# A change to a kernel

A Trainium2 kernel in Tile for eight cores. Each change is traced through the code before it is run; then its result is given, and at the end why.

## The inputs

From the reference program:

~~~python
kernel_name = 'mk_recurrent_d1_jaxref_r8_056844'
~~~

The reference program's inputs, by name, type and shape, before any split over the cores:

~~~text
L0_attn_x: bfloat16 [1, 2048, 128]
L0_attn_Wq: bfloat16 [128, 1024]
L0_attn_Wk: bfloat16 [128, 1024]
L0_attn_Wv: bfloat16 [128, 1024]
L0_attn_Wo: bfloat16 [1024, 128]
L0_attn_W_feat: bfloat16 [64, 128]
L0_ffn_Wr1: bfloat16 [128, 32]
L0_ffn_br1: bfloat16 [32]
L0_ffn_Wr2: bfloat16 [32, 8]
L0_ffn_br2: bfloat16 [8]
L0_ffn_Ws1: bfloat16 [128, 512]
L0_ffn_bs1: bfloat16 [512]
L0_ffn_Ws2: bfloat16 [512, 128]
L0_ffn_bs2: bfloat16 [128]
L0_ffn_We1: bfloat16 [8, 128, 512]
L0_ffn_be1: bfloat16 [8, 512]
L0_ffn_We2: bfloat16 [8, 512, 128]
L0_ffn_be2: bfloat16 [8, 128]
~~~

## The kernel

This version passes the check below.

~~~python
import ml_dtypes
import numpy as np
import concourse.bass as bass
import concourse.tile as tile
from concourse import mybir
F32 = mybir.dt.float32
BF16 = mybir.dt.bfloat16
ACT = mybir.ActivationFunctionType
ALU = mybir.AluOpType
AX = mybir.AxisListType
C8 = ("core_a", "core_b", "hbm")
def input_shard_spec():
    return {
        "L0_attn_x": (None, C8, None),
        "L0_attn_Wq": (None, C8),
        "L0_attn_Wk": (None, C8),
        "L0_attn_Wv": (None, C8),
    }
SCHEDULE = """
K0.b0 K0c.V K1.b1 V0.b2 K2.b0 K1c.A K3.b1 K0s.V K1s.V V0c.A A0.big K3c.V K2c.A B0.big A0x.A K2s.G
B0x.A Q2.b0 R0.b2 Q3.b1 K3s.V R0c.V H0 H0e.V Q3c.V A1.big Q2c.A H1 R1.b2 H1e.V V1.b1 Q0.b0 A1x.A H2
R1c.V V1c.V B1.big P1.G A2.big H2e.V Q2s.V Q0c.A P2.G H3 Q3s.G H3e.V B1x.A R2.b0 A2x.A V2.b1 H4
B2.big Q0s.V R2c.V H4e.V H5 V2c.V Ra.V Rb.V B2x.A P6.G H5e.V Rx.A C0.big Rc.V Q1.b1 Q1c.V P4.G H6
Q1s.G H6e.V C2.big C0x.A V3.b2 Rd.V H7 A3.big C2x.A Re.V B3.big Rf.V H7e.V Ry.A H8 S00.b1 V3c.V Rg.V
Rh.V A3x.A B3x.A H8e.V Ri.V P3.G Rj.V S21.b0 H9 C3.big C3x.A H9e.V S00m.V C1.big H10 S21m.V R3.b2
S01.b1 H10e.V C1x.A R3c.V S01m.V H11 S30.b0 S30m.V H11e.A G8.b2 LD.A H12 S10.b1 G8a.V P5.G F1.big
S10m.V S20.b0 S11.b2 S31.b1 F1x.A F2.big F3.big H12e.A S20m.V S31m.V S11m.V G0.b1 H13 G0a.V F2x.A
Y30.b2 H13e.A G1.b0 Y30d.V F3x.A F4.big Y30r.V Y30u.V G2.b1 G1a.V Y20.b2 G2a.V H14 Y20d.V Y20r.V
Y20u.V F4x.A G3.b0 G3a.V F5.big F5x.A G4.b1 Y10.b2 H14e.A G4a.V Y01.b0 F6.big Y01d.V G5.b1 F6x.A
P7.G F7.big Y10d.V Y01r.V Y10r.V Y10u.V Y01u.V Y31.b0 G5a.V Y00.b2 Y31d.V Y31r.V G6.b1 Y00d.V Y31u.V
F7x.A Y00r.V G7.b0 G6a.V Y00u.V Y21.b1 G7a.V Y11.b2 Y21d.V Y11d.V T3.b0 Y21r.V Y21u.V Y11r.V Y11u.V
gs.A T3c.A T2.b1 T2c.A T0.b0 T1.b2 T1c.A T0c.V XX WO.b0 END.V
"""
class InOrder:
    def __init__(self, tc, eng):
        self.tc, self.eng = tc, eng
    def __getattr__(self, name):
        fn = getattr(self.eng, name)
        def call(*args, **kwargs):
            return self.tc.keep_in_program_order(fn(*args, **kwargs))
        return call
def kernel(tc, ins, outs):
    nc = tc.nc
    pe, act_e, dve, pool = (InOrder(tc, e) for e in (nc.tensor, nc.scalar, nc.vector, nc.gpsimd))
    out = outs[0]
    x_in = ins["L0_attn_x"]
    groups = [list(range(8))]
    HD, NF, P, D = 64, 128, 128, 128
    V1 = HD + 1
    NC = 16
    zrow = nc.inline_tensor(np.zeros((1, 9, 512), ml_dtypes.bfloat16), name="zero_row")
    with tc.sbuf_pool(name="const", bufs=1) as cp, \
         tc.sbuf_pool(name="work", bufs=1) as wp, \
         tc.psum_pool(name="psum", bufs=1) as pp:
        def big(name="big"):
            return pp.tile([P, 2, 512], F32, name=name, tag="big", bufs=2)
        def small(shape, dt=F32, tag="b0"):
            return pp.tile(shape, dt, name=tag, tag=tag, bufs=1)
        xt = cp.tile([P, 2, D], BF16, name="xt")
        wq = cp.tile([P, P], BF16, name="wq")
        wk = cp.tile([P, P], BF16, name="wk")
        wv = cp.tile([P, P], BF16, name="wv")
        wf = cp.tile([P, NF], BF16, name="wf")
        w1 = cp.tile([P, 9, 512], BF16, name="w1")
        wl = cp.tile([P, 9, 512], BF16, name="wl")
        w1f = cp.tile([P, 9, 512], BF16, name="w1f")
        w2 = cp.tile([P, 9, 4, D], BF16, name="w2")
        wr1 = cp.tile([P, 32], BF16, name="wr1")
        br1b = cp.tile([32, 1], BF16, name="br1b")
        wr2b = cp.tile([33, 8], BF16, name="wr2b")
        b2 = cp.tile([9, D], BF16, name="b2")
        wo = cp.tile([P, 8, D], BF16, name="wo")
        We1 = ins["L0_ffn_We1"].rearrange("e c i -> c e i")
        We2 = ins["L0_ffn_We2"].rearrange("e (p j) c -> p e j c", j=4)
        def bcast(ap2d):
            return ap2d.broadcast_to([P] + list(ap2d.shape[1:]))
        Ws1 = ins["L0_ffn_Ws1"].rearrange("c (o i) -> c o i", o=1)
        def load_w1(eng, lo, hi):
            src = Ws1 if lo == 8 else We1[:, lo:hi, :]
            eng.dma_start(out=w1[1:P, lo:hi, :], in_=src[1:P])
            eng.dma_start(out=wl[1:P, lo:hi, :], in_=src[0:1].broadcast_to([P - 1, hi - lo, 512]))
        nc.sync.dma_start(out=xt[:], in_=x_in[0].rearrange("(p t) d -> p t d", t=2))
        load_w1(nc.scalar, 8, 9)
        nc.sync.dma_start(out=wl[0:1, :, :], in_=zrow[:, :, :])
        nc.sync.dma_start(out=w1[0:1, 8, :], in_=ins["L0_ffn_bs1"].rearrange("(o i) -> o i", o=1))
        nc.sync.dma_start(out=w1[0:1, 0:8, :], in_=ins["L0_ffn_be1"].rearrange("(o e) i -> o e i", o=1))
        load_w1(nc.sync, 0, 1)
        nc.sync.dma_start(out=wk[:], in_=ins["L0_attn_Wk"][:, :])
        nc.sync.dma_start(out=wq[:], in_=ins["L0_attn_Wq"][:, :])
        nc.sync.dma_start(out=wf[0:64, :], in_=ins["L0_attn_W_feat"][:, :])
        nc.sync.dma_start(out=wf[64:128, :], in_=ins["L0_attn_W_feat"][:, :])
        nc.sync.dma_start(out=wv[:], in_=ins["L0_attn_Wv"][:, :])
        nc.sync.dma_start(out=wr1[:], in_=ins["L0_ffn_Wr1"][:, :])
        nc.sync.dma_start(out=wr2b[0:32, :], in_=ins["L0_ffn_Wr2"][:, :])
        nc.sync.dma_start(out=wr2b[32:33, :], in_=ins["L0_ffn_br2"].rearrange("(o e) -> o e", o=1))
        nc.sync.dma_start(out=br1b[:], in_=ins["L0_ffn_br1"].rearrange("(p o) -> p o", o=1))
        nc.sync.dma_start(out=b2[0:8, :], in_=ins["L0_ffn_be2"][:, :])
        nc.sync.dma_start(out=b2[8:9, :], in_=ins["L0_ffn_bs2"].rearrange("(o c) -> o c", o=1))
        nc.sync.dma_start(out=w2[:, 8], in_=ins["L0_ffn_Ws2"].rearrange("(p j) c -> p j c", j=4))
        for lo, hi in ((1, 3), (3, 5), (5, 8)):
            load_w1(nc.sync, lo, hi)
        nc.sync.dma_start(out=w2[:, 0:4], in_=We2[:, 0:4])
        nc.sync.dma_start(out=w2[:, 4:8], in_=We2[:, 4:8])
        nc.sync.dma_start(out=wo[:], in_=ins["L0_attn_Wo"].rearrange("(b p) c -> p b c", p=P))
        zz = cp.tile([P, 512], BF16, name="zz")
        dve.memset(zz[:], 0.0)
        warm = big()
        for i in range(8):
            pe.matmul(warm[:, i % 2, :], zz[:, 0:P], zz[:], start=True, stop=True)
        r1 = wp.tile([33, 256], F32, name="r1")
        wt = wp.tile([P, 2, 9], F32, name="wt")
        wtT = wp.tile([9, 256], BF16, name="wtT")
        epst = cp.tile([P, 1], F32, name="epst")
        dve.memset(epst[:], 1e-5)
        neg = cp.tile([P, NF], BF16, name="neg")
        dve.memset(neg[:], -0.5)
        dve.memset(r1[32:33, :], 1.0)
        dve.memset(wt[:, :, 8:9], 1.0)
        wsc = cp.tile([P, 1], F32, name="wsc")
        act_e.activation(wsc[:], epst[:], ACT.Sqrt)
        ones = cp.tile([P, P], F32, name="ones")
        pool.memset(ones[:], 1.0)
        ident = cp.tile([P, P], BF16, name="ident")
        pool.affine_select(out=ident[:], in_=ones[:], compare_op=ALU.is_equal, fill=0.0,
                                base=0, pattern=[[-1, P]], channel_multiplier=1)
        ident_f = cp.tile([P, P], F32, name="ident_f")
        pool.affine_select(out=ident_f[:], in_=ones[:], compare_op=ALU.is_equal, fill=0.0,
                                base=0, pattern=[[-1, P]], channel_multiplier=1)
        cm = cp.tile([P, 4, P], F32, name="cm")
        for i in range(4):
            pool.affine_select(out=cm[:, i, :], in_=ones[:], compare_op=ALU.is_ge, fill=0.0,
                                    base=0, pattern=[[1, P]], channel_multiplier=-1)
        vaug = wp.tile([P, NC, 2, V1], BF16, name="vaug")
        pool.memset(vaug[:, :, :, HD:V1], 1.0 / NF)
        def fold(e, eng):
            eng.tensor_tensor(out=w1f[:, e, :], in0=w1[:, e, :], in1=wl[:, e, :], op=ALU.subtract)
        fold(8, pool)
        xnT = wp.tile([P, 256], BF16, name="xnT")
        xnF = wp.tile([P, 256], BF16, name="xnF")
        xlT = wp.tile([P, 256], BF16, name="xlT")
        xh = wp.tile([P, 2, D], BF16, name="xh")
        xn = wp.tile([P, 2, D], F32, name="xn")
        xl = wp.tile([P, 2, D], BF16, name="xl")
        st = wp.tile([P, 2, 6], F32, name="st")
        mv = wp.tile([P, 2, 2], F32, name="mv")
        rs = wp.tile([P, 2, 1], F32, name="rs")
        for t in range(2):
            dve.bn_stats(out=st[:, t, :], in_=xt[:, t, :])
            dve.bn_aggr(out=mv[:, t, :], in_=st[:, t, :])
        act_e.activation(rs[:], mv[:, :, 1:2], ACT.Sqrt, bias=epst[:])
        dve.reciprocal(rs[:], rs[:])
        tp = small([P, 2, P], BF16)
        for t in range(2):
            dve.tensor_scalar(out=xh[:, t, :], in0=xt[:, t, :], scalar1=mv[:, t, 0:1], scalar2=rs[:, t, :],
                                    op0=ALU.subtract, op1=ALU.mult)
            pe.transpose(tp[:, t, :], xh[:, t, :], ident[:])
        act_e.copy(xnT[:].rearrange("c (p t) -> c t p", t=2), tp[:])
        dve.tensor_copy(xnF[:], xnT[:])
        dve.memset(xnF[0:1, :], 1.0)
        fold(0, dve)
        XA = wp.tile([P, 8, 256], BF16, name="XA")
        XF = XA[:].rearrange("c r s -> c (r s)")
        with tc.collective(replica_groups=groups, shared_outs=[XA[:]], sems=1) as cc:
            (recv,) = cc.sems
            inc = cc.remote_dma_broadcast_einops(XA[:], xnT[:], remote_sem=recv, repeat="R p f -> S p R f")
            cc.wait_inc(recv, inc, acquire=[XA[:]])
        for t in range(2):
            dve.tensor_scalar(out=xn[:, t, :], in0=xt[:, t, :], scalar1=mv[:, t, 0:1], scalar2=rs[:, t, :],
                                    op0=ALU.subtract, op1=ALU.mult)
        dve.tensor_tensor(out=xl[:], in0=xn[:], in1=xh[:], op=ALU.subtract)
        br1f = cp.tile([32, 1], F32, name="br1f")
        pool.tensor_copy(br1f[:], br1b[:])
        wr2f = cp.tile([33, 8], F32, name="wr2f")
        pool.tensor_copy(wr2f[:], wr2b[:])
        facc = wp.tile([P, 2, D], F32, name="facc")
        acts = {}
        tiles = {}
        def ffn1(e):
            ps = tiles["F", e] = big()
            psv = ps[:].rearrange("p a (b n) -> p (a b) n", b=2)
            for j in range(4):
                pe.matmul(psv[:, j, :], w1f[:, e, :].rearrange("p (m j) -> p j m", j=4)[:, j, :], xnF[:], start=True, stop=True)
        def ffn1_act(e):
            ps = tiles.pop(("F", e))
            act = acts[e] = wp.tile([P, 4, 256], BF16, name=f"act{e}")
            act_e.activation(act[:], ps[:].rearrange("p a (b n) -> p (a b) n", b=2), ACT.Silu)
        def ffn2(e, bank):
            act = acts[e]
            po = tiles["G", e] = small([P, 2, D], tag=bank)
            for t in range(2):
                if e == 8:
                    pe.matmul(po[:, t, :], wtT[:, t * P:(t + 1) * P], b2[:], start=True, stop=False)
                for j in range(4):
                    pe.matmul(po[:, t, :], act[:, j, t::2], w2[:, e, j, :], start=(e != 8 and j == 0), stop=(j == 3))
        def ffn2_acc(e):
            po = tiles.pop(("G", e))
            if e == 8:
                dve.tensor_copy(facc[:], po[:])
                return
            for t in range(2):
                dve.scalar_tensor_tensor(out=facc[:, t, :], in0=po[:, t, :], scalar=wt[:, t, e:e + 1], in1=facc[:, t, :], op0=ALU.mult, op1=ALU.add)
        warm = small([P, 256], tag="b1")
        for i in range(6):
            pe.matmul(warm[:], xnT[:, 0:P], xnT[:], start=True, stop=True)
        for e in (8, 0):
            ffn1(e)
            ffn1_act(e)
        def rt(nm, n=8):
            return wp.tile([P, 2, n], F32, name=nm)
        L, m8, dd, ex, pg, ge, us = (rt(n) for n in ("L", "m8", "dd", "ex", "pg", "ge", "us"))
        sm, ss = rt("sm", 1), rt("ss", 1)
        b8 = [P, 2, 8]
        def router(step, bank):
            def pst(shape, dt=F32):
                tiles["R"] = small(shape, dt, tag=bank)
                return tiles["R"]
            if step == "0":
                ps = pst([P, 2, P], BF16)
                for t in range(2):
                    pe.transpose(ps[:, t, :], xl[:, t, :], ident[:])
            elif step == "0c":
                dve.tensor_copy(xlT[:].rearrange("c (p t) -> c t p", t=2), tiles["R"][:])
            elif step == "1":
                ps = pst([32, 256])
                pe.matmul(ps[:], wr1[:], xnT[:], start=True, stop=False)
                pe.matmul(ps[:], wr1[:], xlT[:], start=False, stop=True)
            elif step == "1c":
                dve.tensor_scalar(out=r1[0:32, :], in0=tiles["R"][:], scalar1=br1f[:], scalar2=0.0, op0=ALU.add, op1=ALU.max)
            elif step == "2":
                lg = pst([P, 2, 8])
                for t in range(2):
                    pe.matmul(lg[:, t, :], r1[:, t::2], wr2f[:], start=True, stop=True)
            elif step == "2c":
                dve.tensor_copy(L[:], tiles["R"][:])
            elif step == "a":
                for t in range(2):
                    dve.max(out=m8[:, t, :], in_=L[:, t, :])
            elif step == "b":
                dve.tensor_tensor(out=dd[:], in0=L[:], in1=m8[:, :, 0:1].broadcast_to(b8), op=ALU.subtract)
                dve.tensor_tensor(out=ge[:], in0=L[:], in1=m8[:, :, 1:2].broadcast_to(b8), op=ALU.is_ge)
            elif step == "x":
                act_e.activation(ex[:], dd[:], ACT.Exp)
            elif step == "c":
                dve.reduce_sum(sm[:], ex[:], axis=AX.X)
            elif step == "d":
                dve.reciprocal(sm[:], sm[:])
            elif step == "e":
                dve.tensor_tensor(out=pg[:], in0=ex[:], in1=sm[:].broadcast_to(b8), op=ALU.mult)
            elif step == "f":
                dve.tensor_tensor(out=pg[:], in0=pg[:], in1=sm[:].broadcast_to(b8), op=ALU.subtract)
            elif step == "y":
                act_e.activation(us[:], pg[:], ACT.Exp, scale=0.5)
            elif step == "g":
                dve.tensor_tensor(out=us[:], in0=us[:], in1=ge[:], op=ALU.mult)
            elif step == "h":
                dve.reduce_sum(ss[:], us[:], axis=AX.X)
            elif step == "i":
                dve.reciprocal(ss[:], ss[:])
            elif step == "j":
                dve.tensor_tensor(out=wt[:, :, 0:8], in0=us[:], in1=ss[:].broadcast_to(b8), op=ALU.mult)
            elif step == "3":
                ps = pst([9, 256])
                for t in range(2):
                    pe.transpose(ps[:, t * P:(t + 1) * P], wt[:, t, :], ident_f[:])
            elif step == "3c":
                dve.tensor_copy(wtT[:], tiles["R"][:])
        G4 = 4
        kb = wp.tile([P, G4, 512], BF16, name="kb")
        ks = wp.tile([P, G4, 512], BF16, name="ks")
        qb = wp.tile([P, G4, 512], BF16, name="qb")
        qs = wp.tile([P, G4, 512], BF16, name="qs")
        kp = wp.tile([P, G4, 2, 4, NF], BF16, name="kp")
        kpT = wp.tile([P, G4, 2, 512], BF16, name="kpT")
        qpT = wp.tile([P, G4, 2, 512], BF16, name="qpT")
        sc = wp.tile([P, NC, 2, P], BF16, name="sc")
        Pf = wp.tile([P, NC, 2, V1], BF16, name="Pf")
        yb = wp.tile([P, NC, 2, HD], BF16, name="yb")
        YT = wp.tile([P, 8, 256], BF16, name="YT")
        YTf = YT[:].rearrange("p r s -> p (r s)")
        pS = pp.tile([P, 2, V1], F32, name="pS")
        R = [slice(0, 64), slice(64, 128)]
        dn = wp.tile([P, NC, 2, 1], F32, name="dn")
        yall = wp.tile([P, 8, 256], BF16, name="yall")
        gs = wp.tile([P, 2, D], F32, name="gs")
        res = wp.tile([P, 2, D], BF16, name="res")
        pr = wp.tile([P, 2, D], F32, name="pr")
        engines = {"A": act_e, "V": dve, "G": pool}
        def copy(eng, dst, src, scale=None):
            if eng == "A":
                act_e.copy(dst, src) if scale is None else act_e.mul(dst, src, scale)
            elif scale is None:
                engines[eng].tensor_copy(dst, src)
            else:
                engines[eng].tensor_scalar(out=dst, in0=src, scalar1=scale, scalar2=None, op0=ALU.mult)
        def proj(kind, G, what, arg):
            w, b, s = {"K": (wk, kb, ks), "Q": (wq, qb, qs)}[kind]
            if what == "":
                ps = tiles[kind, G] = small([P, 512], tag=arg)
                pe.matmul(ps[:], w[:], XF[:, G * 512:(G + 1) * 512], start=True, stop=True)
            elif what == "c":
                copy(arg, b[:, G, :], tiles.pop((kind, G))[:])
            else:
                engines[arg].tensor_tensor(out=s[:, G, :], in0=b[:, G, :], in1=b[:, G, :], op=ALU.mult)
        def vproj(G, what, arg):
            if what == "":
                ps = tiles["V", G] = small([P, 4, P], tag=arg)
                for i in range(4):
                    c = 4 * G + i
                    pe.matmul(ps[:, i, :], XF[:, c * P:(c + 1) * P], wv[:], start=True, stop=True)
            else:
                ps = tiles.pop(("V", G))
                copy(arg, vaug[:, 4 * G:4 * G + 4, :, 0:HD], ps[:].rearrange("p i (a e) -> p i a e", a=2), 1.0 / NF)
        def feat_k(G, what):
            if what == "":
                ps = tiles["A", G] = big()
                psv = ps[:].rearrange("p a (i f) -> p a i f", i=4)
                for i in range(4):
                    tk = slice(i * P, (i + 1) * P)
                    for a in range(2):
                        pe.matmul(psv[:, a, i, :], kb[R[a], G, tk], wf[R[a], :], start=True, stop=False)
                    for a in range(2):
                        pe.matmul(psv[:, a, i, :], ks[R[a], G, tk], neg[R[a], :], start=False, stop=True)
            else:
                act_e.activation(kp[:, G], tiles.pop(("A", G))[:].rearrange("p a (i f) -> p a i f", i=4), ACT.Exp)
        def feat_T(kind, G, what):
            b, s, f = {"B": (kb, ks, kpT), "C": (qb, qs, qpT)}[kind]
            if what == "":
                ps = tiles[kind, G] = big()
                for a in range(2):
                    pe.matmul(ps[:, a, :], wf[R[a], :], b[R[a], G, :], start=True, stop=False)
                for a in range(2):
                    pe.matmul(ps[:, a, :], neg[R[a], :], s[R[a], G, :], start=False, stop=True)
            else:
                act_e.activation(f[:, G], tiles.pop((kind, G))[:], ACT.Exp)
        def scores(G, h, what, arg):
            if what == "":
                ps = tiles["S", G, h] = small([P, 2, 2, P], tag=arg)
                for i in range(2):
                    tk = slice((2 * h + i) * P, (2 * h + i + 1) * P)
                    for a in range(2):
                        pe.matmul(ps[:, i, a, :], kpT[:, G, a, tk], qpT[:, G, a, tk], start=True, stop=True)
            else:
                c = 4 * G + 2 * h
                ps = tiles.pop(("S", G, h))
                dve.tensor_tensor(out=sc[:, c:c + 2], in0=ps[:], in1=cm[:].rearrange("p (i a) k -> p i a k", i=2), op=ALU.mult)
        def chain(c, what, arg):
            if what == "":
                for a in range(2):
                    pe.matmul(pS[:, a, :], kp[:, c // 4, a, c % 4, :], vaug[:, c, a, :], start=(c == 0 and a == 0), stop=True, skip_group_check=True)
            else:
                copy(arg, Pf[:, c + 1], pS[:])
        def yout(G, h, what, arg):
            c0 = 4 * G + 2 * h
            d = dn[:, c0:c0 + 2]
            if what == "":
                ps = tiles["Y", G, h] = small([P, 2, 2, V1], tag=arg)
                for i in range(2):
                    c = c0 + i
                    tk = slice((2 * h + i) * P, (2 * h + i + 1) * P)
                    for a in range(2):
                        pe.matmul(ps[:, i, a, :], sc[:, c, a, :], vaug[:, c, a, :], start=True, stop=(c == 0))
                        if c > 0:
                            pe.matmul(ps[:, i, a, :], qpT[:, G, a, tk], Pf[:, c, a, :], start=False, stop=True)
            elif what == "d":
                dve.tensor_scalar(out=d, in0=tiles["Y", G, h][:, :, :, HD:V1], scalar1=1e-6, scalar2=None, op0=ALU.add)
            elif what == "r":
                dve.reciprocal(d, d)
            else:
                ps = tiles.pop(("Y", G, h))
                dve.tensor_tensor(out=yb[:, c0:c0 + 2], in0=ps[:, :, :, 0:HD], in1=d.broadcast_to([P, 2, 2, HD]), op=ALU.mult)
        def ytr(G, what, arg):
            if what == "":
                ps = tiles["T", G] = small([P, 4, P], BF16, tag=arg)
                for i in range(4):
                    pe.transpose(ps[:, i, :], yb[:, 4 * G + i].rearrange("p a e -> p (a e)"), ident[:])
            else:
                copy(arg, YTf[:, G * 512:(G + 1) * 512], tiles.pop(("T", G))[:].rearrange("p i s -> p (i s)"))
        def exchange():
            with tc.collective(replica_groups=groups, shared_outs=[yall[:]], sems=1) as cc:
                (recv,) = cc.sems
                inc = cc.remote_dma_broadcast_einops(yall[:], YT[:], remote_sem=recv, rearrange="R P S F -> S P R F")
                cc.wait_inc(recv, inc, acquire=[yall[:]])
        def wout(bank):
            pw = tiles["W"] = small([P, 2, D], tag=bank)
            for t in range(2):
                for hp in range(8):
                    pe.matmul(pw[:, t, :], yall[:, hp, t::2], wo[:, hp, :], start=(hp == 0), stop=(hp == 7))
        def finish():
            pw = tiles["W"]
            for t in range(2):
                act_e.activation(gs[:, t, :], facc[:, t, :], ACT.Silu)
            for t in range(2):
                dve.tensor_tensor(out=pr[:, t, :], in0=pw[:, t, :], in1=gs[:, t, :], op=ALU.mult)
                dve.tensor_tensor(out=res[:, t, :], in0=pr[:, t, :], in1=xt[:, t, :], op=ALU.add)
        for token in SCHEDULE.split():
            name, _, arg = token.partition(".")
            k, rest = name[0], name[1:]
            if name == "XX":
                exchange()
            elif name == "WO":
                wout(arg)
            elif name == "END":
                finish()
            elif name in ("LD", "gs"):
                continue
            elif k in "KQ":
                proj(k, int(rest[0]), rest[1:], arg)
            elif k == "V":
                vproj(int(rest[0]), rest[1:], arg)
            elif k == "A":
                feat_k(int(rest[0]), rest[1:])
            elif k in "BC":
                feat_T(k, int(rest[0]), rest[1:])
            elif k == "S":
                scores(int(rest[0]), int(rest[1]), rest[2:], arg)
            elif k == "H":
                chain(int(rest.rstrip("e")), "e" if rest.endswith("e") else "", arg)
            elif k == "Y":
                yout(int(rest[0]), int(rest[1]), rest[2:], arg)
            elif k == "T":
                ytr(int(rest[0]), rest[1:], arg)
            elif k == "R":
                router(rest, arg)
            elif k == "P":
                fold(int(rest), pool)
            elif k == "F":
                ffn1_act(int(rest[0])) if rest.endswith("x") else ffn1(int(rest))
            elif k == "G":
                ffn2_acc(int(rest[0])) if rest.endswith("a") else ffn2(int(rest), arg)
        every = wp.tile([P, 8, 2 * D], BF16, name="every")
        with tc.collective(replica_groups=groups, shared_outs=[every[:]], sems=1) as cc:
            (recv,) = cc.sems
            inc = cc.remote_dma_broadcast_einops(every[:], res[:].rearrange("p t d -> p (t d)"), remote_sem=recv, repeat="R p f -> S p R f")
            cc.wait_inc(recv, inc, acquire=[every[:]])
        nc.sync.dma_start(out=out[0].rearrange("(r p t) d -> p r (t d)", r=8, t=2), in_=every[:])
~~~

## The check

Each version is built for the chip and then run in the instruction-level simulator with its race detector on. The run must end, and the outputs must be finite and agree with the reference within bounds. A version can fail by a data race, a semaphore race, a deadlock, NaN or inf, wrong values, a read of memory that it has not written, or a refusal by the build. The simulator fills memory that was never written with NaN and refuses most reads of bytes that still belong to an earlier tile. Tile gives a tile its slot at its first write; tiles of one tag take their slots in the order in which the code first writes them, while other ready work may be reordered; a deadlock over slots is found when the kernel is built.

## Change 1, to the kernel above

~~~diff
--- before.py
+++ after.py
@@ -17,19 +17,19 @@
         "L0_attn_Wv": (None, C8),
     }
 SCHEDULE = """
-K0.b0 K0c.V K1.b1 V0.b2 K2.b0 K1c.A K3.b1 K0s.V K1s.V V0c.A A0.big K3c.V K2c.A B0.big A0x.A K2s.G
-B0x.A Q2.b0 R0.b2 Q3.b1 K3s.V R0c.V H0 H0e.V Q3c.V A1.big Q2c.A H1 R1.b2 H1e.V V1.b1 Q0.b0 A1x.A H2
-R1c.V V1c.V B1.big P1.G A2.big H2e.V Q2s.V Q0c.A P2.G H3 Q3s.G H3e.V B1x.A R2.b0 A2x.A V2.b1 H4
-B2.big Q0s.V R2c.V H4e.V H5 V2c.V Ra.V Rb.V B2x.A P6.G H5e.V Rx.A C0.big Rc.V Q1.b1 Q1c.V P4.G H6
-Q1s.G H6e.V C2.big C0x.A V3.b2 Rd.V H7 A3.big C2x.A Re.V B3.big Rf.V H7e.V Ry.A H8 S00.b1 V3c.V Rg.V
-Rh.V A3x.A B3x.A H8e.V Ri.V P3.G Rj.V S21.b0 H9 C3.big C3x.A H9e.V S00m.V C1.big H10 S21m.V R3.b2
-S01.b1 H10e.V C1x.A R3c.V S01m.V H11 S30.b0 S30m.V H11e.A G8.b2 LD.A H12 S10.b1 G8a.V P5.G F1.big
-S10m.V S20.b0 S11.b2 S31.b1 F1x.A F2.big F3.big H12e.A S20m.V S31m.V S11m.V G0.b1 H13 G0a.V F2x.A
-Y30.b2 H13e.A G1.b0 Y30d.V F3x.A F4.big Y30r.V Y30u.V G2.b1 G1a.V Y20.b2 G2a.V H14 Y20d.V Y20r.V
-Y20u.V F4x.A G3.b0 G3a.V F5.big F5x.A G4.b1 Y10.b2 H14e.A G4a.V Y01.b0 F6.big Y01d.V G5.b1 F6x.A
-P7.G F7.big Y10d.V Y01r.V Y10r.V Y10u.V Y01u.V Y31.b0 G5a.V Y00.b2 Y31d.V Y31r.V G6.b1 Y00d.V Y31u.V
-F7x.A Y00r.V G7.b0 G6a.V Y00u.V Y21.b1 G7a.V Y11.b2 Y21d.V Y11d.V T3.b0 Y21r.V Y21u.V Y11r.V Y11u.V
-gs.A T3c.A T2.b1 T2c.A T0.b0 T1.b2 T1c.A T0c.V XX WO.b0 END.V
+LX.A R0.b2 Q3.b0 R0c.V K0.b1 Q0.b2 Q3c.V K0c.A K1.b0 Q0c.V K0s.V V0.b1 Q3s.V R1.b2 K1c.A Q0s.V V0c.A
+A0 R1c.V B0 K1s.G A0x.A R2.b1 R2c.V Q2.b0 B0x.A Ra.V Q1.b2 K2.b1 Q2c.V H0 A1 Q1c.A C0 Rb.V P2.G
+H0e.V K2c.V H1 Q1s.V A1x.A C0x.A V3.b0 Rx.A K3.b1 V1.b2 H1e.V H2 B1 V3c.V K3c.V Rc.V V1c.V Q2s.G
+H2e.A Rd.V C1 H3 H3e.V S01.b0 K2s.G S00.b1 K3s.V S00m.V V2.b2 H4 Re.V B1x.A C3 H4e.V Rf.V Y00.b1
+S01m.V H5 C1x.A P3.G V2c.A Y00d.V S10.b2 S10m.V B2 C3x.A Ry.A H5e.A C2 Rg.V H6 Y00r.V Rh.V Y01.b0
+Y00u.V Ri.V Y10.b1 S11.b2 H6e.V H7 P1.G Y01d.V B2x.A C2x.A Rj.V Y10d.V A2 Y01r.V Y10r.V S11m.V B3
+S20.b2 Y01u.V H7e.A P4.G Y10u.V R3.b0 Y11.b1 A2x.A S20m.V B3x.A H8 A3 Y11d.V H8e.V A3x.A LS.A H9
+Y11r.V H9e.A S31.b2 R3c.V Y11u.V P7.G S21.b0 S31m.V P5.G S21m.V F1 S30.b1 H10 G8.b2 H10e.V T1.b0 H11
+S30m.V H11e.V F3 G8a.V P6.G Y21.b1 T1c.A H12 F1x.A G0.b0 H12e.V H13 Y21d.V T0.b2 F2 Y21r.V G0a.V
+Y21u.V H13e.A H14 T0c.V F3x.A Y20.b0 Y20d.V G1.b1 H14e.V F4 F2x.A Y20r.V Y31.b2 G1a.V Y20u.V Y31d.V
+Y31r.V Y31u.V F7 Y30.b0 G2.b1 F4x.A F5 F7x.A Y30d.V T2.b2 F5x.A Y30r.V Y30u.V G3.b0 G2a.V T3.b1 F6
+T3c.A T2c.V G4.b2 F6x.A XX W1.b0 W0.b0 G3a.V G5.b1 G6.b0 G4a.V G7.b2 G5a.V G6a.V G7a.V g1.A m1.V
+g0.A m0.V a0.V END.V
 """
 class InOrder:
     def __init__(self, tc, eng):
@@ -158,12 +158,11 @@
         dve.tensor_copy(xnF[:], xnT[:])
         dve.memset(xnF[0:1, :], 1.0)
         fold(0, dve)
-        XA = wp.tile([P, 8, 256], BF16, name="XA")
-        XF = XA[:].rearrange("c r s -> c (r s)")
-        with tc.collective(replica_groups=groups, shared_outs=[XA[:]], sems=1) as cc:
-            (recv,) = cc.sems
-            inc = cc.remote_dma_broadcast_einops(XA[:], xnT[:], remote_sem=recv, repeat="R p f -> S p R f")
-            cc.wait_inc(recv, inc, acquire=[XA[:]])
+        XA = [wp.tile([P, 8, P], BF16, name=f"XA{u}") for u in range(2)]
+        with tc.collective(replica_groups=groups, shared_outs=[x[:] for x in XA], sems=2) as cc:
+            incs = [cc.remote_dma_broadcast_einops(XA[u][:], xnT[:, u * P:(u + 1) * P], remote_sem=cc.sems[u], repeat="R p f -> S p R f") for u in range(2)]
+            for u in range(2):
+                cc.wait_inc(cc.sems[u], incs[u], acquire=[XA[u][:]])
         for t in range(2):
             dve.tensor_scalar(out=xn[:, t, :], in0=xt[:, t, :], scalar1=mv[:, t, 0:1], scalar2=rs[:, t, :],
                                     op0=ALU.subtract, op1=ALU.mult)
@@ -264,6 +263,10 @@
                     pe.transpose(ps[:, t * P:(t + 1) * P], wt[:, t, :], ident_f[:])
             elif step == "3c":
                 dve.tensor_copy(wtT[:], tiles["R"][:])
+        def tokens(g):
+            return XA[g % 2][:].rearrange("c r s -> c (r s)")[:, (g // 2) * 512:(g // 2 + 1) * 512]
+        def chunk(g, i):
+            return 8 * (g // 2) + 2 * i + g % 2
         G4 = 4
         kb = wp.tile([P, G4, 512], BF16, name="kb")
         ks = wp.tile([P, G4, 512], BF16, name="ks")
@@ -276,7 +279,6 @@
         Pf = wp.tile([P, NC, 2, V1], BF16, name="Pf")
         yb = wp.tile([P, NC, 2, HD], BF16, name="yb")
         YT = wp.tile([P, 8, 256], BF16, name="YT")
-        YTf = YT[:].rearrange("p r s -> p (r s)")
         pS = pp.tile([P, 2, V1], F32, name="pS")
         R = [slice(0, 64), slice(64, 128)]
         dn = wp.tile([P, NC, 2, 1], F32, name="dn")
@@ -296,7 +298,7 @@
             w, b, s = {"K": (wk, kb, ks), "Q": (wq, qb, qs)}[kind]
             if what == "":
                 ps = tiles[kind, G] = small([P, 512], tag=arg)
-                pe.matmul(ps[:], w[:], XF[:, G * 512:(G + 1) * 512], start=True, stop=True)
+                pe.matmul(ps[:], w[:], tokens(G), start=True, stop=True)
             elif what == "c":
                 copy(arg, b[:, G, :], tiles.pop((kind, G))[:])
             else:
@@ -305,8 +307,7 @@
             if what == "":
                 ps = tiles["V", G] = small([P, 4, P], tag=arg)
                 for i in range(4):
-                    c = 4 * G + i
-                    pe.matmul(ps[:, i, :], XF[:, c * P:(c + 1) * P], wv[:], start=True, stop=True)
+                    pe.matmul(ps[:, i, :], tokens(G)[:, i * P:(i + 1) * P], wv[:], start=True, stop=True)
             else:
                 ps = tiles.pop(("V", G))
                 copy(arg, vaug[:, 4 * G:4 * G + 4, :, 0:HD], ps[:].rearrange("p i (a e) -> p i a e", a=2), 1.0 / NF)
@@ -345,8 +346,9 @@
                 dve.tensor_tensor(out=sc[:, c:c + 2], in0=ps[:], in1=cm[:].rearrange("p (i a) k -> p i a k", i=2), op=ALU.mult)
         def chain(c, what, arg):
             if what == "":
+                g, i = 2 * (c // 8) + c % 2, c % 8 // 2
                 for a in range(2):
-                    pe.matmul(pS[:, a, :], kp[:, c // 4, a, c % 4, :], vaug[:, c, a, :], start=(c == 0 and a == 0), stop=True, skip_group_check=True)
+                    pe.matmul(pS[:, a, :], kp[:, g, a, i, :], vaug[:, 4 * g + i, a, :], start=(c == 0 and a == 0), stop=True, skip_group_check=True)
             else:
                 copy(arg, Pf[:, c + 1], pS[:])
         def yout(G, h, what, arg):
@@ -355,10 +357,10 @@
             if what == "":
                 ps = tiles["Y", G, h] = small([P, 2, 2, V1], tag=arg)
                 for i in range(2):
-                    c = c0 + i
+                    c, q = chunk(G, 2 * h + i), c0 + i
                     tk = slice((2 * h + i) * P, (2 * h + i + 1) * P)
                     for a in range(2):
-                        pe.matmul(ps[:, i, a, :], sc[:, c, a, :], vaug[:, c, a, :], start=True, stop=(c == 0))
+                        pe.matmul(ps[:, i, a, :], sc[:, q, a, :], vaug[:, q, a, :], start=True, stop=(c == 0))
                         if c > 0:
                             pe.matmul(ps[:, i, a, :], qpT[:, G, a, tk], Pf[:, c, a, :], start=False, stop=True)
             elif what == "d":
@@ -374,35 +376,37 @@
                 for i in range(4):
                     pe.transpose(ps[:, i, :], yb[:, 4 * G + i].rearrange("p a e -> p (a e)"), ident[:])
             else:
-                copy(arg, YTf[:, G * 512:(G + 1) * 512], tiles.pop(("T", G))[:].rearrange("p i s -> p (i s)"))
+                v, u = G // 2, G % 2
+                copy(arg, YT[:, 4 * v:4 * v + 4, u * P:(u + 1) * P], tiles.pop(("T", G))[:])
         def exchange():
             with tc.collective(replica_groups=groups, shared_outs=[yall[:]], sems=1) as cc:
                 (recv,) = cc.sems
                 inc = cc.remote_dma_broadcast_einops(yall[:], YT[:], remote_sem=recv, rearrange="R P S F -> S P R F")
                 cc.wait_inc(recv, inc, acquire=[yall[:]])
-        def wout(bank):
-            pw = tiles["W"] = small([P, 2, D], tag=bank)
-            for t in range(2):
-                for hp in range(8):
-                    pe.matmul(pw[:, t, :], yall[:, hp, t::2], wo[:, hp, :], start=(hp == 0), stop=(hp == 7))
-        def finish():
-            pw = tiles["W"]
-            for t in range(2):
+        def wout(t, bank):
+            pw = tiles["W", t] = small([P, D], tag=bank)
+            for hp in range(8):
+                pe.matmul(pw[:], yall[:, hp, t::2], wo[:, hp, :], start=(hp == 0), stop=(hp == 7))
+        def finish(step, t):
+            if step == "g":
                 act_e.activation(gs[:, t, :], facc[:, t, :], ACT.Silu)
-            for t in range(2):
-                dve.tensor_tensor(out=pr[:, t, :], in0=pw[:, t, :], in1=gs[:, t, :], op=ALU.mult)
+            elif step == "m":
+                dve.tensor_tensor(out=pr[:, t, :], in0=tiles["W", t][:], in1=gs[:, t, :], op=ALU.mult)
+            else:
                 dve.tensor_tensor(out=res[:, t, :], in0=pr[:, t, :], in1=xt[:, t, :], op=ALU.add)
         for token in SCHEDULE.split():
             name, _, arg = token.partition(".")
             k, rest = name[0], name[1:]
             if name == "XX":
                 exchange()
-            elif name == "WO":
-                wout(arg)
+            elif k == "W":
+                wout(int(rest), arg)
+            elif k in "gma" and rest in ("0", "1"):
+                finish(k, int(rest))
+            elif k == "L":
+                act_e.activation(wsc[:], epst[:], ACT.Exp if rest == "X" else ACT.Silu)
             elif name == "END":
-                finish()
-            elif name in ("LD", "gs"):
-                continue
+                finish("a", 1)
             elif k in "KQ":
                 proj(k, int(rest[0]), rest[1:], arg)
             elif k == "V":
~~~

### Trace

1. The diff in order:
- SCHEDULE: a new token order, and so new PSUM tag assignments on b0, b1, b2 and big.
- XA: one [128, 8, 256] tile becomes two [128, 8, 128] tiles, with two semaphores and two broadcasts.
- New helpers `tokens` and `chunk`. `proj` and `vproj` read `tokens(G)`.
- `chain` and `yout`: new indices into kp, vaug, sc and Pf.
- `ytr`: its copy writes a strided piece of YT.
- `wout` and `finish`: split per t, with one [P, D] PSUM tile each.
- Dispatch: W, g/m/a and L are new; WO, LD and gs are gone.

2. Does the split exchange fill what `tokens` reads? XA[u] receives `xnT[:, u * P:(u + 1) * P]` from all ranks, with `sems[u]` and `incs[u]` paired, and each `wait_inc` acquires its own tile. `tokens(3)` takes XA[1] columns 512 to 1023, which are ranks 4 to 7. Each semaphore has one sender call and one wait. This closes.

3. Do the group numbers match the token order? Rank r, half u is chunk 2r+u. Group g=2v+u, slot i is rank 4v+i, so chunk 8v+2i+u. `chunk(0,0)`=0, `chunk(1,0)`=1, `chunk(2,1)`=10, `chunk(3,3)`=15. `chain` inverts this: c=1 gives g=1, i=0; c=10 gives g=2, i=1; c=15 is never scheduled. The last chain step is H14, whose evacuation writes Pf[15]. In `yout`, q=4G+2h+i is the storage index for sc and vaug, and c indexes Pf. The mapping closes.

4. Does `ytr` put the data in the right place? For G=3, v=1 and u=1, so the target is `YT[:, 4:8, 128:256]`, shape [128, 4, 128], equal to the PSUM tile [P, 4, P]. Rank 4+i, half 1 is chunk 8+2i+1. T1, T0, T2 and T3 cover all four blocks before XX. This closes.

5. Dispatch: `W1.b0` goes to `wout(1, "b0")`, and `g1.A` to `finish("g", 1)`. `LX` and `LS` reach the k == "L" branch, and lower-case k does not collide with "A" or "G". END runs `finish("a", 1)`. P1 to P7 each precede the F token of their number. No unknown name appears.

6. Does each `chain` read follow its writers? H0 reads kp group 0 and vaug 0, after A0x and V0c. H1 is c=1, so it reads `kp[:, 1, a, 0, :]` and `vaug[:, 4, a, :]`. The printed order is `H0e.V K2c.V H1 Q1s.V A1x.A ... V1.b2 H1e.V H2 B1 V3c.V K3c.V Rc.V V1c.V`. A1x, the writer of kp group 1, and V1c, the writer of vaug 4 to 7, both come after H1. The vaug memset covers only column 64. Dependencies follow code order, so H1 is ordered before both writers and would read never-written bytes. That is a fault if the program ever runs. H3 (g=1, i=1) follows V1c, H8 follows A2x, and H9 follows A3x; those close.

7. Do the big slots turn over in order? A1 needs A0x, earlier; B1 needs A1x, earlier; B2 needs C1x, earlier; C2 needs C3x, earlier; F1 needs B3x and F3 needs A3x, both earlier; F6 needs F7x, earlier. The big tag closes. PSUM totals 4 banks for big, three small ones and pS: 8 banks, as before.

8. Do the single-slot small tags turn over? On b1: K0c before V0, V0c before R2, R2c before K2, Y00u before Y10, Y21u before G1, G2a before T3, T3c before G5. On b2: Q0c before R1, V2c before S10, S31m before G8, G8a before T0, T2c before G4. On b0: R3c before S21, G0a before Y20, Y30u before G3. Each reader stands ahead of the next writer.

9. The tail is different: `XX W1.b0 W0.b0 G3a.V G5.b1 G6.b0 G4a.V G7.b2 G5a.V G6a.V G7a.V g1.A m1.V g0.A m0.V a0.V END.V`. W1 needs b0 free of G3, whose reader G3a comes later in text but on the Vector queue. G3a needs only G3 and earlier Vector work, so W1 can start. Next question: what frees b0 for W0? The only reader of W1's tile is `dve.tensor_tensor(out=pr[:, t, :], in0=tiles["W", t][:], in1=gs[:, t, :], op=ALU.mult)`, that is m1.

10. Can m1 run before W0? It reads gs[:, 1, :], written by g1, which reads facc[:, 1, :] after G7a's accumulation. G5a needs `tiles["G", 5]`, written by G5 on TensorE. All matmuls go through `InOrder`, whose `keep_in_program_order` puts G5 after W0. The ring is W0 → m1 → g1 → G5a → G5 → W0.

11. Could reordering open the ring? The wrapper holds TensorE to program order. Even without it, G6 takes the same tag b0 after W0, and tiles of one tag are first written in code order. G6 needs W0 to have been read by m0, W0 needs m1, and m1 needs the facc that G6a makes. The ring remains with bufs=1.

12. Are the remaining pieces sound? `wout(t)` reads `yall[:, hp, t::2]` after its acquire, and a [P, D] F32 output is 512 bytes, inside one bank. The L activations have epst as input, written early. Nothing else is found.

13. Two faults stand. H1 reads kp and vaug regions ahead of their writers, which would appear only when the simulator executes it. The b0 ring among W1, W0, m1 and the expert accumulations is certain on every schedule, and a deadlock over slots is found while the kernel is built, before any simulated read. The forecast is a deadlock first.

Verdict before the run: it deadlocks (chance of passing: 2 in 100).

### Result

The version deadlocked.

~~~text
concourse.bass_interp.DeadlockException: Deadlock detected!
Tile b0_821 (needed by I-822, InstMatmult from kernel.py::40) is waiting for a slot of tag 'b0' (without tag= or offset=, a tile's tag is its name) of pool 'psum' (bufs=1); all of that tag's slots are held by b0_812.
If the tiles on a line above must be live at the same time, raise bufs= for their tag or give some of them another tag.
Core 0, ins I-823, InstMatmult from kernel.py::40 deadlocked waiting for instruction I-822, InstMatmult from kernel.py::40 to start in instruction I-823
Core 0, ins I-824, InstMatmult from kernel.py::40 deadlocked waiting for instruction I-823, InstMatmult from kernel.py::40 to start in instruction I-824
~~~

## Trying a fix

Steps 9 and 10 found this ring: b0_821 is W0's tile and b0_812 is W1's, held for m1. A repair must finish G5, G6 and G7 first. Step 6 found H1 too early. Its slip recurs: Y21 reads Pf[14] before H13e; Y20 needs only Pf[8] and Pf[10].

~~~diff
--- before.py
+++ after.py
@@ -20,5 +20,5 @@
 LX.A R0.b2 Q3.b0 R0c.V K0.b1 Q0.b2 Q3c.V K0c.A K1.b0 Q0c.V K0s.V V0.b1 Q3s.V R1.b2 K1c.A Q0s.V V0c.A
 A0 R1c.V B0 K1s.G A0x.A R2.b1 R2c.V Q2.b0 B0x.A Ra.V Q1.b2 K2.b1 Q2c.V H0 A1 Q1c.A C0 Rb.V P2.G
-H0e.V K2c.V H1 Q1s.V A1x.A C0x.A V3.b0 Rx.A K3.b1 V1.b2 H1e.V H2 B1 V3c.V K3c.V Rc.V V1c.V Q2s.G
+H0e.V K2c.V Q1s.V A1x.A C0x.A V3.b0 Rx.A K3.b1 V1.b2 B1 V3c.V K3c.V Rc.V V1c.V H1 H1e.V H2 Q2s.G
 H2e.A Rd.V C1 H3 H3e.V S01.b0 K2s.G S00.b1 K3s.V S00m.V V2.b2 H4 Re.V B1x.A C3 H4e.V Rf.V Y00.b1
 S01m.V H5 C1x.A P3.G V2c.A Y00d.V S10.b2 S10m.V B2 C3x.A Ry.A H5e.A C2 Rg.V H6 Y00r.V Rh.V Y01.b0
@@ -26,8 +26,8 @@
 S20.b2 Y01u.V H7e.A P4.G Y10u.V R3.b0 Y11.b1 A2x.A S20m.V B3x.A H8 A3 Y11d.V H8e.V A3x.A LS.A H9
 Y11r.V H9e.A S31.b2 R3c.V Y11u.V P7.G S21.b0 S31m.V P5.G S21m.V F1 S30.b1 H10 G8.b2 H10e.V T1.b0 H11
-S30m.V H11e.V F3 G8a.V P6.G Y21.b1 T1c.A H12 F1x.A G0.b0 H12e.V H13 Y21d.V T0.b2 F2 Y21r.V G0a.V
-Y21u.V H13e.A H14 T0c.V F3x.A Y20.b0 Y20d.V G1.b1 H14e.V F4 F2x.A Y20r.V Y31.b2 G1a.V Y20u.V Y31d.V
+S30m.V H11e.V F3 G8a.V P6.G Y20.b1 T1c.A H12 F1x.A G0.b0 H12e.V H13 Y20d.V T0.b2 F2 Y20r.V G0a.V
+Y20u.V H13e.A H14 T0c.V F3x.A Y21.b0 Y21d.V G1.b1 H14e.V F4 F2x.A Y21r.V Y31.b2 G1a.V Y21u.V Y31d.V
 Y31r.V Y31u.V F7 Y30.b0 G2.b1 F4x.A F5 F7x.A Y30d.V T2.b2 F5x.A Y30r.V Y30u.V G3.b0 G2a.V T3.b1 F6
-T3c.A T2c.V G4.b2 F6x.A XX W1.b0 W0.b0 G3a.V G5.b1 G6.b0 G4a.V G7.b2 G5a.V G6a.V G7a.V g1.A m1.V
+T3c.A T2c.V G4.b2 F6x.A XX G3a.V G5.b1 G6.b0 G4a.V G7.b2 G5a.V G6a.V G7a.V W1.b0 W0.b1 g1.A m1.V
 g0.A m0.V a0.V END.V
 """
~~~

W1 waits only for G6a and W0 only for G5a, and no later tile takes b0 or b1, so the ring is gone. H1 now follows A1x and V1c, with H1e and H2 behind it. Y20 and Y21 exchange places, which puts Y21 after H13e and leaves every slot turnover and T2 in order. The PSUM total stays at eight banks. What remains is a fault in the split exchange that the build error hid; its recount looks sound. Chance of passing: 87 in 100.

The patched version passed the check.

The run confirms that the patched version builds and passes; it was not run on a chip. The patch cures the ring. The H1 and Y21 hunks were not tested alone. TensorE gives up running W1 and W0 ahead of G5 to G7.

"must finish G5, G6 and G7 first" is too strong: W0 could stay early on a slot that no later expert tile takes, with G6 off b0. "Y20 needs only" holds for Pf alone. "W1 waits only for G6a" holds for its slot; both W tiles also wait for yall. "What remains is a fault in the split exchange" names only a risk: the passing run showed no such fault.

## Why change 1 failed

The rule is in the code: one slot per tag, since `small` sets `bufs=1`, and program order on TensorE through `InOrder`. A tile's reader may not depend on a matmul queued behind the next writer of that tag. The first kernel kept to this with one WO tile, placed after all G tokens.

On a chip. The build stops while the instructions are being ordered, so no program exists and nothing reaches a chip.

The trace in hindsight. The forecast was right. Steps 9 to 11 decided it.

Step 8 is false at "Each reader stands ahead of the next writer": on b0, W1 precedes G3a, W0 precedes m1 and G6 precedes m0; steps 9 to 11 correct it.

Step 13 is false at "Two faults stand": there are three. Y21 uses c = 12 and 14 and stands before H13e, which writes Pf[14].

The early read by H1 (step 6) holds in the code but was not run, like the one by Y21. The patched version has neither: A1x and V1c precede H1, and H13e precedes Y21.

The failing result settles only the ring.

To carry over. When a new schedule puts two tiles on one single-slot PSUM tag, trace the first tile's reader back through all its inputs and check that no producer sits behind the second tile's writer, either on an engine kept in program order or among the later tiles of that tag. When chunk numbering changes too, recheck each chain and output token against the token that writes its group or state.
